# A change to a kernel

A Trainium2 kernel in Tile for eight cores. Each change is traced through the code before it is run; then its result is given, and at the end why.

## The inputs

From the reference program:

~~~python
kernel_name = 'mk_decoder_preln_d1_seqx_r4_11f102'
~~~

The reference program's inputs, by name, type and shape, before any split over the cores:

~~~text
x: bfloat16 [32, 256, 256]
ctx_1024: bfloat16 [32, 256, 256]
L0_attn_ln1_w: bfloat16 [256]
L0_attn_ln1_b: bfloat16 [256]
L0_attn_ln2_w: bfloat16 [256]
L0_attn_ln2_b: bfloat16 [256]
L0_attn_att_tmk: bfloat16 [1, 1, 256]
L0_attn_att_tmv: bfloat16 [1, 1, 256]
L0_attn_att_tmr: bfloat16 [1, 1, 256]
L0_attn_time_decay: bfloat16 [256]
L0_attn_time_first: bfloat16 [256]
L0_attn_Wk: bfloat16 [256, 256]
L0_attn_Wv: bfloat16 [256, 256]
L0_attn_Wr: bfloat16 [256, 256]
L0_attn_Wo: bfloat16 [256, 256]
L0_attn_ffn_tmk: bfloat16 [1, 1, 256]
L0_attn_ffn_tmr: bfloat16 [1, 1, 256]
L0_attn_Wkey: bfloat16 [1024, 256]
L0_attn_Wrec: bfloat16 [256, 256]
L0_attn_Wval: bfloat16 [256, 1024]
L0_ffn_U1: bfloat16 [256, 64]
L0_ffn_V1: bfloat16 [64, 1024]
L0_ffn_b1: bfloat16 [1024]
L0_ffn_U2: bfloat16 [1024, 64]
L0_ffn_V2: bfloat16 [64, 256]
L0_ffn_b2: bfloat16 [256]
~~~

## The kernel

This version passes the check below.

~~~python
import numpy as np
import concourse.bass as bass
from concourse import mybir
from concourse.masks import make_identity
F = mybir.ActivationFunctionType
A = mybir.AluOpType
X = mybir.AxisListType.X
BF = mybir.dt.bfloat16
FP = mybir.dt.float32
EPS = 1e-5
P = 128
NS = 4
T = 256
SKEW = 4
C = 256
CORES = ("core_a", "core_b", "hbm")
def input_shard_spec():
    return {"x": (CORES, None, None), "ctx_1024": (CORES, None, None)}
def _tables():
    p = np.arange(P)
    r = p // 16
    mask = np.zeros((1, 512), np.float32)
    mp = np.zeros((P, 7, 256), np.float32)
    for L in range(1, 8):
        mask[0, (8 + L) * 8:(8 + L) * 8 + L] = -1e18
        mask[0, 128 + L * 8:128 + L * 8 + 8 - L] = -1e18
        for c in range(P):
            mp[c, L - 1, 128 + c if c // 16 >= L else (8 - L) * 16 + c] = 1.0
    mask[0, 256:448] = mask[0, 0:192]
    e8 = np.zeros((P, 8), np.float32)
    e8[p, r] = 1.0
    return mask, mp.reshape(P, -1), e8
def kernel(tc, ins, outs):
    nc = tc.nc
    V, G, S, PE = nc.vector, nc.gpsimd, nc.scalar, nc.tensor
    lp = nc.allow_low_precision(reason="bf16 activations, fp32 accumulation")
    lp.__enter__()
    I = {k.replace("L0_attn_", "a_").replace("L0_ffn_", "f_"): v for k, v in ins.items()}
    x, ctx = I["x"], I["ctx_1024"]
    out = outs[0]
    from contextlib import ExitStack
    es = ExitStack()
    with es:
        cp = es.enter_context(tc.sbuf_pool(name="const", bufs=1))
        wk = es.enter_context(tc.sbuf_pool(name="work", bufs=2))
        pmm = es.enter_context(tc.psum_pool(name="pmm", bufs=1))
        turn = [0]
        def prep_tag():
            turn[0] = (turn[0] + 1) % 4
            return ("wk2", "wk3", "res2", "res3")[turn[0]]
        dr = es.enter_context(tc.tile_pool(name="dr", bufs=2, space=bass.MemoryType.DRAM))
        ident = cp.tile([P, P], BF, name="ident")
        make_identity(nc, ident[:])
        wn = {}
        def load_w(nm):
            R, K = I[nm].shape
            if R * K > 65536:
                t = wk.tile([P, R // P, K], BF, name="n_" + nm, tag="pw")
            else:
                t = cp.tile([P, R // P, K], BF, name="n_" + nm)
            nc.sync.dma_start(out=t[:], in_=I[nm].rearrange("(o p) k -> p o k", p=P))
            wn[nm] = t
        xts = []
        def load_x(s):
            xt = cp.tile([P, 2, C], BF, name=f"xt{s}")
            nc.sync.dma_start(out=xt[:], in_=x[s].rearrange("(i p) c -> p i c", p=P))
            xts.append(xt)
        rows = cp.tile([32, P], BF, name="rows")
        vec = {}
        nrow = 0
        load_x(0)
        for nm in ("a_Wk", "a_Wv", "a_Wr"):
            load_w(nm)
        for k, nm in enumerate(("a_ln1_w", "a_ln1_b", "a_ln2_w", "a_ln2_b", "a_att_tmk", "a_att_tmv", "a_att_tmr",
                                "a_ffn_tmk", "a_ffn_tmr", "a_time_decay", "a_time_first", "f_b1")):
            ap = I[nm]
            if len(ap.shape) == 3:
                ap = ap[0, 0]
            n = ap.shape[0] // P
            (nc.scalar if k % 2 else G).dma_start(out=rows[nrow:nrow + n, :], in_=ap.rearrange("(h p) -> h p", p=P))
            vec[nm] = (nrow, n)
            nrow += n
        for s in range(1, NS):
            load_x(s)
        load_w("a_Wo")
        cts = cp.tile([P, NS * 2, C], BF, name="cts")
        for s in range(NS):
            nc.scalar.dma_start(out=cts[:, 2 * s:2 * s + 2, :], in_=ctx[s].rearrange("(i p) c -> p i c", p=P))
        for nm in ("a_Wkey", "a_Wrec", "a_Wval"):
            load_w(nm)
        mask_d, mp_d, e8_d = (nc.inline_tensor(t, name=f"tbl{k}") for k, t in enumerate(_tables()))
        maskt = cp.tile([1, 512], BF, name="maskt")
        G.dma_start(maskt[:], mask_d[:])
        e8 = cp.tile([P, 8], BF, name="e8")
        G.dma_start(e8[:], e8_d[:])
        mpt = cp.tile([P, 7, 256], BF, name="mpt")
        G.dma_start(mpt[:], mp_d[:].rearrange("p (a b) -> p a b", a=7))
        u1 = cp.tile([P, 2, 64], BF, name="u1")
        nc.sync.dma_start(out=u1[:], in_=I["f_U1"].rearrange("(o p) k -> p o k", p=P))
        v1 = cp.tile([64, 1024], BF, name="v1")
        nc.sync.dma_start(out=v1[:], in_=I["f_V1"][:, :])
        u2 = cp.tile([P, 8, 64], BF, name="u2")
        nc.sync.dma_start(out=u2[:], in_=I["f_U2"].rearrange("(o p) k -> p o k", p=P))
        v2 = cp.tile([65, C], BF, name="v2")
        nc.sync.dma_start(out=v2[0:64, :], in_=I["f_V2"][:, :])
        nc.sync.dma_start(out=v2[64:65, :], in_=I["f_b2"].rearrange("(o p) -> o p", o=1))
        ones = cp.tile([1, P], BF, name="ones")
        V.memset(ones[:], 1.0)
        neghalf = cp.tile([P, 4], FP, name="neghalf")
        V.memset(neghalf[:], -0.5)
        pv = pmm.tile([P, 32], BF, name="pv", tag=prep_tag())
        PE.transpose(pv[:, :nrow], rows[:nrow, :], ident[:nrow, :nrow])
        vecs = cp.tile([P, 32], FP, name="vecs")
        V.tensor_copy(vecs[:, :nrow], pv[:, :nrow])
        def vc(nm, h):
            a, n = vec[nm]
            return vecs[:, a + h:a + h + 1]
        om = cp.tile([P, 5, 2], FP, name="om")
        a0 = vec["a_att_tmk"][0]
        V.tensor_scalar(om[:].rearrange("p a b -> p (a b)"), vecs[:, a0:a0 + 10], -1.0, 1.0, A.mult, A.add)
        wdec = cp.tile([P, 2], FP, name="wdec")
        a0 = vec["a_time_decay"][0]
        S.activation(wdec[:], vecs[:, a0:a0 + 2], F.Exp)
        V.tensor_scalar(wdec[:], wdec[:], -1.0, None, A.mult)
        uh = cp.tile([P, 2], FP, name="uh")
        a0 = vec["a_time_first"][0]
        V.tensor_scalar(uh[:], vecs[:, a0:a0 + 2], 0.5, None, A.mult)
        def wtrans(nm, c):
            t = wn[nm]
            R = t.shape[1]
            for o0 in range(0, R, 4):
                n = min(4, R - o0)
                ps = pmm.tile([P, 512], BF, name="wtp", tag=prep_tag())
                for o in range(n):
                    PE.transpose(ps[:, o * P:(o + 1) * P], t[:, o0 + o, c * P:(c + 1) * P], ident[:])
                yield o0 * P, ps, n * P
        W = {}
        def wpair(nm, mixi, mixname):
            R = wn[nm].shape[1] * P
            wa = cp.tile([P, 2, R], BF, name="wa_" + nm)
            wb = cp.tile([P, 2, R], BF, name="wb_" + nm)
            W[nm] = (wa, wb)
            for c in range(2):
                for c0, ps, n in wtrans(nm, c):
                    V.tensor_scalar(wa[:, c, c0:c0 + n], ps[:, :n], vc(mixname, c), None, A.mult)
                    S.activation(wb[:, c, c0:c0 + n], ps[:, :n], F.Copy, scale=om[:, mixi, c:c + 1])
                    yield
        def wsingle(nm, K, scale):
            wa = cp.tile([P, K // P, wn[nm].shape[1] * P], BF, name="wt_" + nm)
            W[nm] = wa
            for c in range(K // P):
                for c0, ps, n in wtrans(nm, c):
                    S.activation(wa[:, c, c0:c0 + n], ps[:, :n], F.Copy, scale=scale)
                    yield
        ct = cp.tile([P, 16, NS * T], BF, name="ct")
        def cprep():
            for s in range(NS):
                for h in range(2):
                    ps = pmm.tile([P, 512], BF, name="ctp", tag=prep_tag())
                    for i in range(2):
                        PE.transpose(ps[:, i * P:(i + 1) * P], cts[:, 2 * s + i, h * P:(h + 1) * P], ident[:])
                    S.activation(ct[:, 8 - h, s * T:(s + 1) * T], ps[:, :T], F.Copy)
                if s % 2 == 1:
                    cs = slice((s - 1) * T, (s + 1) * T)
                    for j in range(1, 8):
                        nc.sync.dma_start(out=ct[0:P - 16 * j, j - 1, cs], in_=ct[16 * j:P, 8, cs])
                        nc.sync.dma_start(out=ct[P - 16 * j:P, j - 1, cs], in_=ct[0:16 * j, 7, cs])
                    for L in range(1, 8):
                        nc.sync.dma_start(out=ct[0:16 * L, 8 + L, cs], in_=ct[0:16 * L, 8, cs])
                        nc.sync.dma_start(out=ct[16 * L:P, 8 + L, cs], in_=ct[0:P - 16 * L, 8, cs])
                yield
        def prep():
            yield from cprep()
            yield from wsingle("a_Wo", 256, 0.5)
            yield from wpair("a_Wrec", 4, "a_ffn_tmr")
            yield from wpair("a_Wkey", 3, "a_ffn_tmk")
            yield from wsingle("a_Wval", 1024, 0.5)
        for nm, mixi, mixname in (("a_Wk", 0, "a_att_tmk"), ("a_Wv", 1, "a_att_tmv"), ("a_Wr", 2, "a_att_tmr")):
            for _ in wpair(nm, mixi, mixname):
                pass
        def stats(src, nm):
            st = wk.tile([P, 2, 6], FP, name="st_" + nm)
            mv = wk.tile([P, 2, 2], FP, name="mv_" + nm)
            for i in range(2):
                V.bn_stats(st[:, i, :], src[:, i, :])
            for i in range(2):
                V.bn_aggr(mv[:, i, :], st[:, i, :])
            return mv
        def normed(src, mv, nm):
            rs = wk.tile([P, 2, 2], FP, name="rs_" + nm)
            mr = wk.tile([P, 2], FP, name="mr_" + nm)
            G.tensor_scalar(rs[:, 0, :], mv[:, :, 1], EPS, None, A.add)
            G.tensor_scalar(mr[:], mv[:, :, 0], -1.0, None, A.mult)
            G.tensor_tensor(rs[:, 0, :], rs[:, 0, :], neghalf[:, :2], A.pow)
            G.tensor_tensor(rs[:, 1, :], mr[:], rs[:, 0, :], A.mult)
            n = wk.tile([P, 2, C], BF, name="n_" + nm)
            for i in range(2):
                S.activation(n[:, i, :], src[:, i, :], F.Identity, bias=rs[:, 1, i:i + 1], scale=rs[:, 0, i:i + 1])
            return n
        def feat_major(n, nm, s):
            ps = pmm.tile([P, 2, T], BF, name="tp_" + nm, tag=f"wk{s}")
            for h in range(2):
                for i in range(2):
                    PE.transpose(ps[:, h, i * P:(i + 1) * P], n[:, i, h * P:(h + 1) * P], ident[:])
            return ps
        def chain(s):
            xt = xts[s]
            mv = stats(xt, "1")
            rs = wk.tile([P, 2, 2], FP, name="rs1")
            V.tensor_scalar(rs[:, 0, :], mv[:, :, 1], EPS, None, A.add)
            V.tensor_scalar(rs[:, 1, :], mv[:, :, 1], 1.0 + EPS, EPS * EPS, A.mult, A.add)
            yield
            G.tensor_tensor(rs[:].rearrange("p a b -> p (a b)"), rs[:].rearrange("p a b -> p (a b)"), neghalf[:, :4], A.pow)
            yield
            nmr = wk.tile([P, 2], FP, name="nmr")
            V.scalar_tensor_tensor(nmr[:], mv[:, :, 0], -1.0, rs[:, 0, :], A.mult, A.mult)
            nmr1 = wk.tile([P, 2], FP, name="nmr1")
            V.scalar_tensor_tensor(nmr1[:], mv[:, :, 0], -1.0, rs[:, 1, :], A.mult, A.mult)
            n0 = wk.tile([P, 2, C], BF, name="n0")
            n1 = wk.tile([P, 2, C], BF, name="n1")
            for i in range(2):
                S.activation(n1[:, i, :], xt[:, i, :], F.Identity, bias=nmr1[:, i:i + 1], scale=rs[:, 1, i:i + 1])
            yield
            ps = feat_major(n1, "1", s)
            h1 = wk.tile([P, 2, T + 2], BF, name="h1")
            for h in range(2):
                G.memset(h1[:, h, 0:2], 0.0)
                S.activation(h1[:, h, 2:], ps[:, h, :], F.Identity, bias=vc("a_ln1_b", h), scale=vc("a_ln1_w", h))
            def mixmm(ps, wab, hb, m0, N=P):
                for c in range(2):
                    PE.matmul(ps, lhsT=wab[0][:, c, m0:m0 + N], rhs=hb[:, c, 2:], start=c == 0, stop=False)
                    PE.matmul(ps, lhsT=wab[1][:, c, m0:m0 + N], rhs=hb[:, c, 1:T + 1], start=False, stop=c == 1)
            yield
            pk = pmm.tile([P, 2, T], FP, name="pk", tag=f"wk{s}")
            for m in range(2):
                mixmm(pk[:, m, :], W["a_Wk"], h1, m * P)
            ks = wk.tile([P, 2, T], FP, name="ks")
            S.activation(ks[:], pk[:], F.Copy)
            yield
            pvv = pmm.tile([P, 2, T], FP, name="pvv", tag=f"res{s}")
            for m in range(2):
                mixmm(pvv[:, m, :], W["a_Wv"], h1, m * P)
            vs = wk.tile([P, 2, T], BF, name="vs")
            S.activation(vs[:], pvv[:], F.Copy)
            pr = pmm.tile([P, 2, T], FP, name="pr", tag=f"wk{s}")
            for m in range(2):
                mixmm(pr[:, m, :], W["a_Wr"], h1, m * P)
            thr = wk.tile([P, 2, T], BF, name="thr")
            S.activation(thr[:], pr[:], F.Tanh, scale=0.5)
            yield
            pp = wk.tile([P, 2, T + 1], FP, name="pp")
            G.memset(pp[:, :, 0:1], -1e38)
            for h in range(2):
                V.tensor_tensor_scan(pp[:, h, 1:], wdec[:, h:h + 1].to_broadcast([P, T]), ks[:, h, :], -1e38, A.add, A.max)
            yield
            z1 = wk.tile([P, 2, T], BF, name="z1")
            z2 = wk.tile([P, 2, T], BF, name="z2")
            z3 = wk.tile([P, 2, T], BF, name="z3")
            G.tensor_tensor(z1[:], pp[:, :, 0:T], pp[:, :, 1:], A.subtract)
            G.tensor_tensor(z2[:], ks[:], pp[:, :, 1:], A.subtract)
            G.tensor_tensor(z3[:], ks[:], pp[:, :, 0:T], A.subtract)
            yield
            e1, th, e2 = z1, z3, z2
            for h in range(2):
                S.activation(e1[:, h, :], z1[:, h, :], F.Exp, bias=wdec[:, h:h + 1])
                S.activation(th[:, h, :], z3[:, h, :], F.Tanh, bias=uh[:, h:h + 1], scale=0.5)
            S.activation(e2[:], z2[:], F.Exp)
            e2v = wk.tile([P, 2, T], BF, name="e2v")
            V.tensor_tensor(e2v[:], e2[:], vs[:], A.mult)
            yield
            ab = wk.tile([P, 2, 2, T + 2], BF, name="ab")
            G.memset(ab[:, :, :, 0:1], 0.0)
            for h in range(2):
                V.tensor_tensor_scan(ab[:, 0, h, 1:T + 1], e1[:, h, :], e2v[:, h, :], 0.0, A.mult, A.add)
                V.tensor_tensor_scan(ab[:, 1, h, 1:T + 1], e1[:, h, :], e2[:, h, :], 0.0, A.mult, A.add)
            yield
            s1 = wk.tile([P, 2, T], BF, name="s1")
            sv = wk.tile([P, 2, 2, T], BF, name="sv")
            V.tensor_scalar(s1[:], th[:], -0.5, 0.5, A.mult, A.add)
            V.tensor_scalar(sv[:, 1], th[:], 0.5, 0.5, A.mult, A.add)
            V.tensor_tensor(sv[:, 0], sv[:, 1], vs[:], A.mult)
            nd = wk.tile([P, 2, 2, T], BF, name="nd")
            for k in range(2):
                V.tensor_tensor(nd[:, k], ab[:, k, :, 0:T], s1[:], A.mult)
            V.tensor_tensor(nd[:], nd[:], sv[:], A.add)
            yield
            rd = wk.tile([P, 2, T], BF, name="rd")
            V.reciprocal(rd[:], nd[:, 1])
            V.tensor_scalar(thr[:], thr[:], 1.0, None, A.add)
            yy = wk.tile([P, 2, T], BF, name="yy")
            V.tensor_tensor(yy[:], nd[:, 0], thr[:], A.mult)
            V.tensor_tensor(yy[:], yy[:], rd[:], A.mult)
            yield
            for i in range(2):
                S.activation(n0[:, i, :], xt[:, i, :], F.Identity, bias=nmr[:, i:i + 1], scale=rs[:, 0, i:i + 1])
            res = pmm.tile([P, 2, C], FP, name="res", tag=f"res{s}")
            for i in range(2):
                for c in range(2):
                    PE.matmul(res[:, i, :], lhsT=yy[:, c, i * P:(i + 1) * P], rhs=W["a_Wo"][:, c, :], start=i + c == 0, stop=False, skip_group_check=True)
            PE.matmul(res[:], lhsT=ident[:], rhs=n0[:], start=False, stop=True, skip_group_check=True)
            yield
            mv = stats(res, "2")
            n2 = normed(res, mv, "2")
            yield
            ps = feat_major(n2, "2", s)
            h2 = wk.tile([P, 2, T + 2], BF, name="h2")
            for h in range(2):
                G.memset(h2[:, h, 0:2], 0.0)
                S.activation(h2[:, h, 2:], ps[:, h, :], F.Identity, bias=vc("a_ln2_b", h), scale=vc("a_ln2_w", h))
            yield
            prec = pmm.tile([P, 2, C], FP, name="prec", tag=f"wk{s}")
            for i in range(2):
                for c in range(2):
                    PE.matmul(prec[:, i, :], lhsT=h2[:, c, 2 + i * P:2 + (i + 1) * P], rhs=W["a_Wrec"][0][:, c, :], start=c == 0, stop=False)
                    PE.matmul(prec[:, i, :], lhsT=h2[:, c, 1 + i * P:1 + (i + 1) * P], rhs=W["a_Wrec"][1][:, c, :], start=False, stop=c == 1)
            thc = wk.tile([P, 2, C], BF, name="thc")
            S.activation(thc[:], prec[:], F.Tanh, scale=0.5)
            yield
            kk = wk.tile([P, 8, T], BF, name="kk", tag="kk", bufs=3)
            for g in range(4):
                yield
                pkk = pmm.tile([P, 2, T], FP, name="pkk", tag=f"wk{s}")
                for m in range(2):
                    mixmm(pkk[:, m, :], W["a_Wkey"], h2, (2 * g + m) * P)
                S.activation(kk[:, 2 * g:2 * g + 2, :], pkk[:], F.Relu)
                if g % 2:
                    S.activation(kk[:, 2 * g:2 * g + 2, :], kk[:, 2 * g:2 * g + 2, :], F.Square)
                else:
                    V.tensor_tensor(kk[:, 2 * g:2 * g + 2, :], kk[:, 2 * g:2 * g + 2, :], kk[:, 2 * g:2 * g + 2, :], A.mult)
            yield
            pkv = pmm.tile([P, 2, C], FP, name="pkv", tag=f"wk{s}")
            for i in range(2):
                for c in range(8):
                    PE.matmul(pkv[:, i, :], lhsT=kk[:, c, i * P:(i + 1) * P], rhs=W["a_Wval"][:, c, :], start=c == 0, stop=c == 7)
            yield
            gk = wk.tile([P, 2, C], BF, name="gk")
            V.scalar_tensor_tensor(gk[:], thc[:], 1.0, pkv[:], A.add, A.mult)
            PE.matmul(res[:], lhsT=ident[:], rhs=xt[:], start=False, stop=False, skip_group_check=True)
            PE.matmul(res[:], lhsT=ident[:], rhs=gk[:], start=False, stop=True, skip_group_check=True)
            yield
            mv = stats(res, "3")
            n3 = normed(res, mv, "3")
            yield
            ps = feat_major(n3, "3", s)
            qT = wk.tile([P, 2, T], BF, name="qT")
            V.tensor_copy(qT[:], ps[:])
            cseq = ct[:, :, s * T:(s + 1) * T]
            yield
            prod = wk.tile([P, 24, T], BF, name="prod", tag="big")
            for a in range(0, 16, 4):
                V.tensor_tensor(prod[:, a:a + 4, :], cseq[:, a:a + 4, :], qT[:, 1:2, :].to_broadcast([P, 4, T]), A.mult)
            for a in range(0, 8, 4):
                V.tensor_tensor(prod[:, 16 + a:20 + a, :], cseq[:, 8 + a:12 + a, :], qT[:, 0:1, :].to_broadcast([P, 4, T]), A.mult)
            yield
            sc = pmm.tile([P, 2, 256], FP, name="sc", tag=f"wk{s}")
            PE.matmul(sc[:], lhsT=ones[:], rhs=maskt[:], start=True, stop=True)
            for i in range(2):
                for jj in range(24):
                    k = jj if jj <= 16 else 40 - jj
                    PE.matmul(sc[:, i, k * 8:k * 8 + 8], lhsT=prod[:, jj, i * P:(i + 1) * P], rhs=e8[:], start=False, stop=jj == 23, skip_group_check=True)
            yield
            nm = wk.tile([P, 2, 16], BF, name="nm")
            V.tensor_reduce(nm[:, :, 0:8], sc[:, :, 0:128].rearrange("p i (j r) -> p i r j", r=8), axis=X, op=A.max, negate=True)
            V.tensor_reduce(nm[:, :, 8:16], sc[:, :, 128:192].rearrange("p i (j r) -> p i r j", r=8), axis=X, op=A.max, negate=True)
            for i in range(2):
                PE.matmul(sc[:, i, 0:128], lhsT=ident[:], rhs=nm[:, i:i + 1, 0:8].to_broadcast([P, 16, 8]), start=False, stop=False, skip_group_check=True)
                PE.matmul(sc[:, i, 128:192], lhsT=ident[:], rhs=nm[:, i:i + 1, 8:16].to_broadcast([P, 8, 8]), start=False, stop=True, skip_group_check=True)
            yield
            pe = wk.tile([P, 2, 192], BF, name="pe")
            S.activation(pe[:], sc[:, :, 0:192], F.Exp, scale=0.25)
            yield
            sm = wk.tile([P, 2, 16], FP, name="sm")
            V.tensor_reduce(sm[:, :, 0:8], pe[:, :, 0:128].rearrange("p i (j r) -> p i r j", r=8), axis=X, op=A.add)
            V.tensor_reduce(sm[:, :, 8:16], pe[:, :, 128:192].rearrange("p i (j r) -> p i r j", r=8), axis=X, op=A.add)
            rsm = wk.tile([P, 2, 16], BF, name="rsm")
            V.reciprocal(rsm[:], sm[:])
            V.tensor_tensor(pe[:, :, 0:128].rearrange("p i (j r) -> p i j r", r=8), pe[:, :, 0:128].rearrange("p i (j r) -> p i j r", r=8),
                            rsm[:, :, 0:8].unsqueeze(2).to_broadcast([P, 2, 16, 8]), A.mult)
            V.tensor_tensor(pe[:, :, 128:192].rearrange("p i (j r) -> p i j r", r=8), pe[:, :, 128:192].rearrange("p i (j r) -> p i j r", r=8),
                            rsm[:, :, 8:16].unsqueeze(2).to_broadcast([P, 2, 8, 8]), A.mult)
            pem = pe[:, :, 72:128].rearrange("p i (l r) -> p i l r", r=8)[:, :, :, 0:7]
            V.tensor_tensor(pem, pem, pe[:, :, 143:192].rearrange("p i (l r) -> p i l r", r=7), A.add)
            yield
            pt = pmm.tile([P, 2, T], BF, name="pt", tag=f"wk{s}")
            for i in range(2):
                PE.transpose(pt[:, 0, i * P:(i + 1) * P], pe[:, i, 0:128], ident[:])
                PE.transpose(pt[0:8, 1, i * P:(i + 1) * P], pe[:, i, 128:136], ident[:])
            pu = wk.tile([P, 2, T], BF, name="pu")
            V.tensor_copy(pu[:, 0, :], pt[:, 0, :])
            S.activation(pu[0:8, 1, :], pt[0:8, 1, :], F.Copy)
            du = dr.tile([8, 17, T], BF, name="du")
            nc.sync.dma_start(out=du[:, 0:16, :].rearrange("r t k -> t r k"), in_=pu[:, 0, :])
            nc.sync.dma_start(out=du[:, 16, :], in_=pu[0:8, 1, :])
            yield
            pw = wk.tile([P, 17, T], BF, name="pw", tag="pw")
            for a, b in ((0, 8), (8, 17)):
                nc.sync.dma_start(out=pw[:, a:b, :], in_=du[:, a:b, :].unsqueeze(1).to_broadcast([8, 16, b - a, T]))
            yield
            V.tensor_tensor(pw[:, 0:8, :], pw[:, 0:8, :], cseq[:, 0:8, :], A.mult)
            V.tensor_tensor(pw[:, 8:16, :], pw[:, 8:16, :], cseq[:, 8:16, :], A.mult)
            V.tensor_tensor(pw[:, 16, :], pw[:, 16, :], cseq[:, 8, :], A.mult)
            for i in range(2):
                ts = slice(i * P, (i + 1) * P)
                for t in range(9):
                    PE.matmul(res[:, i, P:2 * P], lhsT=pw[:, t, ts], rhs=ident[:], start=False, stop=False, skip_group_check=True)
                PE.matmul(res[:, i, 0:P], lhsT=pw[:, 16, ts], rhs=ident[:], start=False, stop=False, skip_group_check=True)
                for L in range(1, 8):
                    c0 = 16 * (8 - L)
                    PE.matmul(res[:, i, c0:], lhsT=pw[:, 8 + L, ts], rhs=mpt[:, L - 1, c0:], start=False, stop=L == 7, skip_group_check=True)
            yield
            mv = stats(res, "4")
            n4 = normed(res, mv, "4")
            yield
            ps = feat_major(n4, "4", s)
            nT = wk.tile([P, 2, T], BF, name="nT")
            V.tensor_copy(nT[:], ps[:])
            yield
            pp1 = pmm.tile([P, 2, T], FP, name="pp1", tag=f"wk{s}")
            for c in range(2):
                PE.matmul(pp1[0:64, 0, :], lhsT=u1[:, c, :], rhs=nT[:, c, :], start=c == 0, stop=c == 1)
            p1 = wk.tile([64, T], BF, name="p1")
            S.activation(p1[:], pp1[0:64, 0, :], F.Copy)
            yield
            hh = wk.tile([P, 8, T], BF, name="hh", tag="kk", bufs=3)
            for g in range(4):
                yield
                ph = pmm.tile([P, 2, T], FP, name="ph", tag=f"wk{s}")
                for m in range(2):
                    f = 2 * g + m
                    PE.matmul(ph[:, m, :], lhsT=v1[:, f * P:(f + 1) * P], rhs=p1[:], start=True, stop=True)
                for m in range(2):
                    f = 2 * g + m
                    S.activation(hh[:, f, :], ph[:, m, :], F.Gelu_apprx_tanh, bias=vc("f_b1", f))
            yield
            pq = pmm.tile([P, 2, T], FP, name="pq", tag=f"wk{s}")
            for c in range(8):
                PE.matmul(pq[0:64, 0, :], lhsT=u2[:, c, :], rhs=hh[:, c, :], start=c == 0, stop=c == 7)
            q1 = wk.tile([65, T], BF, name="q1")
            G.memset(q1[64:65, :], 1.0)
            S.activation(q1[0:64, :], pq[0:64, 0, :], F.Copy)
            for i in range(2):
                PE.matmul(res[:, i, :], lhsT=q1[:, i * P:(i + 1) * P], rhs=v2[:], start=False, stop=True, skip_group_check=True)
            yield
            ot = wk.tile([P, 2, C], BF, name="ot")
            S.activation(ot[:], res[:], F.Copy)
            yield
            inc = cc.remote_dma_broadcast_einops(evs[s][:], ot[:].rearrange("p i c -> p (i c)"), remote_sem=cc.sems[s], repeat="R p f -> S R p f")
            yield
            yield
            cc.wait_inc(cc.sems[s], inc, acquire=[evs[s][:]])
            for rk in range(8):
                nc.sync.dma_start(out=out[rk * NS + s].rearrange("(i p) c -> p i c", p=P),
                                  in_=evs[s][rk].rearrange("p (i c) -> p i c", i=2))
        evs = [dr.tile([8, P, 2 * C], BF, name=f"ev{s}", bufs=1) for s in range(NS)]
        cc = es.enter_context(tc.collective(replica_groups=[list(range(8))], shared_outs=[e[:] for e in evs], sems=NS))
        live, t = [prep()], 0
        while live or t <= SKEW * (NS - 1):
            if t % SKEW == 0 and t // SKEW < NS:
                live.append(chain(t // SKEW))
            live = [g for g in live if next(g, live) is not live]
            t += 1
~~~

## The check

Each version is built for the chip and then run in the instruction-level simulator with its race detector on. The run must end, and the outputs must be finite and agree with the reference within bounds. A version can fail by a data race, a semaphore race, a deadlock, NaN or inf, wrong values, a read of memory that it has not written, or a refusal by the build. The simulator fills memory that was never written with NaN and refuses most reads of bytes that still belong to an earlier tile. Tile gives a tile its slot at its first write; tiles of one tag take their slots in the order in which the code first writes them, while other ready work may be reordered; a deadlock over slots is found when the kernel is built.

## Change 1, to the kernel above

~~~diff
--- before.py
+++ after.py
@@ -11,7 +11,7 @@
 P = 128
 NS = 4
 T = 256
-SKEW = 4
+SKEW = 7
 C = 256
 CORES = ("core_a", "core_b", "hbm")
 def input_shard_spec():
~~~

### Trace

1. The diff has one hunk. `SKEW = 4` becomes `SKEW = 7`. It is read only in `while live or t <= SKEW * (NS - 1)` and in `if t % SKEW == 0 and t // SKEW < NS: live.append(chain(t // SKEW))`. It alters no shape or tag. It alters the order in which the four chains emit code, and so the order of first writes in shared tags: the two-slot `work` tags, `kk` with three slots, `pw`, `du`, and the PSUM tags `wk2`, `wk3`, `res2`, `res3` that `prep` borrows.

2. Driver loop by hand. At t=0, `live` is prep and chain 0. Chain 1 joins at t=7, chain 2 at t=14, chain 3 at t=21. The bound is now t <= 21, so the loop cannot end before chain 3 is appended. A finished generator returns `live` and drops out. All four chains are created once each.

3. Segments of a chain, counted by yields: 0 stats, 3 `feat_major`, 4 `pk`, 5 `pvv`/`pr`, 12 `n0` and `res`, 15 `prec`, 17 to 20 the four `kk` groups, 21 `pkv`, 25 `prod`, 30 `du`, 31 `pw` load, 32 `pw` products, 37 to 40 `hh`, 41 `pq`, 42 `ot`, 43 send, 45 wait. Chain s runs segment k at t = 7s + k.

4. Does any weight get read before prep writes it? Prep yields 4 (cprep) + 2 (Wo) + 2 (Wrec) + 4 (Wkey) + 8 (Wval) = 20, so it writes at t=0 to 19 and stands first in `live`. Chain 0 does not move: Wo is written at t=4,5 and read at 12; Wrec at 6,7 and read at 15; Wkey at 8 to 11 and read at 17; Wval at 12 to 19 and read at 21; `ct` at 0 to 3 and read at 25. Later chains read later still. Every `W[...]` name exists before use.

5. Can prep and a chain block each other over borrowed PSUM tags? Chain 2 first writes `wk2` at t=17 and `res2` at t=19 (`pvv`). The long-lived `res` of chain 2 takes `res2` at t=26, chain 3's `res3` at t=33. Seven allocations precede the loop; with prep's own, its allocations at t=16 to 19 take `wk2`, `wk3`, `res2`, `res3`. The `res2` use at t=18 is consumed by its own `S.activation` before `pvv` at t=19. No prep tile queues behind a long-held `res`.

6. Two-slot `work` tags: chain s+2 reuses the slot of chain s, 14 ticks later (8 before). Longest lives are `rs` (0 to 12), `nmr` (2 to 12), `thr` (5 to 11), `thc` (15 to 22) and `h2` (14 to 20). All end within 14 ticks, so each old tile's last access is emitted before the new first write. With 8 ticks `rs` had to wait on code emitted later; here that dependence vanishes.

7. Tag `kk`, three slots, two uses per chain. First writes: kk0 17, kk1 24, kk2 31, hh0 37, kk3 38, hh1 44, hh2 51, hh3 58. Each is last read four ticks after its first write. hh0 takes the slot of kk0, done at 21; kk3 that of kk1, done at 28; hh1 that of kk2, done at 35. No cycle.

8. Tag `pw`: Wkey and Wval hold both slots until their transposes at t=11 and t=19. Chain `pw` loads come at 31, 38, 45, 52 and are finished with one tick later. `du` is written at 30 and 37, again at 44 and 51, after reads at 31 and 38.

9. Could the collective hang with the new order? Sends come at t = 43, 50, 57, 64 and waits at 45, 52, 59, 66. With skew 4 they were 43, 47, 51, 55 and 45, 49, 53, 57: the same alternation. Each chain has its own `cc.sems[s]` and `evs[s]`, and on every core the send is emitted ahead of the wait it satisfies, so peers cannot wait on one another in a circle.

10. PSUM accumulation: `res` is [P,2,256] fp32 = 2048 bytes, one bank per tag, eight tags for eight banks. The Trainium skill's PSUM page says a first matmul clears bits over its whole bank; the opening `start=i + c == 0` clears only its own chain's bank, whatever the skew.

11. Weighing: no fault found. The riskiest overlap is prep with chain 2 on `wk2`/`res2` at t=17 to 19, closed by each prep tile's copy-out in the segment that fills it. The forecast is a pass.

Verdict before the run: it passes the check (chance of passing: 95 in 100).

### Result

The version passed the check.

## Why change 1 passed

A near version deadlocked:

~~~text
concourse.bass_interp.DeadlockException: Deadlock detected!
Tile q1_2054 (needed by I-2055, InstMemset from kernel.py::439) is waiting for a slot of tag 'q1' (without tag= or offset=, a tile's tag is its name) of pool 'work' (bufs=2); all of that tag's slots are held by q1_1965, q1_2008.
Tile wtp_907 (needed by I-908, InstMatmult from kernel.py::135) is waiting for a slot of tag 'res2' of pool 'pmm' (bufs=1); all of that tag's slots are held by res_845.
Tile wtp_941 (needed by I-942, InstMatmult from kernel.py::135) is waiting for a slot of tag 'res3' of pool 'pmm' (bufs=1); all of that tag's slots are held by res_935.
[cut]
~~~

From that version to this one:

~~~diff
--- before.py
+++ after.py
@@ -12,5 +12,5 @@
 NS = 4
 T = 256
-SKEW = 2
+SKEW = 7
 C = 256
 CORES = ("core_a", "core_b", "hbm")
~~~

The place most likely to break is prep borrowing one-slot PSUM tags through `return ("wk2", "wk3", "res2", "res3")[turn[0]]`. The last prep tiles, for `a_Wval`, take `res2` at t=18 and `res3` at t=19. A chain's `res` takes `res{s}` in segment 12 and keeps it until `S.activation(ot[:], res[:], F.Copy)` in segment 42. Between them segment 21 reads all of `W["a_Wval"]`.

`SKEW` sets the order. At 7, chain 2's `res` is first written at t=14+12=26 and chain 3's at t=33, both after prep's last tile.

At 2, these came at t=16 and t=18, so prep's `wtp` for `res2` (t=18) and `res3` (t=19) queued behind them. Those `res` tiles cannot be released until Wval is complete, and Wval needs those `wtp` tiles: a cycle. The message names its two waits, and the code gives the way back through Wval: `wtp_907` waits for `res2`, held by `res_845`, and `wtp_941` for `res3`, held by `res_935`. The `q1_2054` wait is likely downstream, since every chain needs Wval.

The rule, one slot per tag granted in the code's order of first writes, comes from the stated check, the code's `bufs=1` and the message.

On a chip. No chip run of this version is shown, and a pass in the simulator leaves that open.

The trace in hindsight. Step 5 decided it: it ran the tag rotation to `wk2`, `wk3`, `res2`, `res3` at t=16 to 19, placed the long-lived `res` at t=26 and t=33, and closed with "No prep tile queues behind a long-held `res`". That is the order the near version reverses. Step 4 supplies the other half, Wval written through t=19 and read at segment 21, though the two were not joined into the cycle an early `res` would make.

Step 1 lists too much. From a skew of 4 to 7, the order of first writes changes only in `kk` and in the four borrowed PSUM tags. The two-slot `work` tags, `pw` and `du` are still taken by chains 0, 1, 2, 3 in that order, and only the distance between their uses grows. The segment numbers, the 20 prep yields, and the `kk`, `pw`, `du`, send and wait ticks all recount. The pass settles at the build the slot doubts of steps 6 to 8, and for the simulator the collective order of step 9.

To carry over. When a change shifts the stagger of chains that share one-slot tags with a preparation stage, compare the tick of the last borrowed tile with the tick at which each long-held tile takes that tag, and check whether the holder needs that stage's output before release.
